# A change to a kernel

A Trainium2 kernel in raw Bass. Each change is traced through the code before it is run; then its result is given, and at the end why.

## The inputs

From the reference program:

~~~python
kernel_name = 'mk_adj_resnorm_d2_adj_r2_df4b3c'
_drawn_inputs = setup_inputs
def setup_inputs(seed: int=0):
    np.random.seed(seed)
    _w = jnp.asarray
    def _rec_inputs():
        import jax
        import jax.numpy as jnp
        _gk = jax.random.key(seed)
        x = -0.0002928 + 1 * jax.random.normal(jax.random.fold_in(_gk, 1), (4096, 256), jnp.float32)
        _a = jax.random.bernoulli(jax.random.fold_in(_gk, 2), 0.00195312, (4096, 4096))
        adj = _a.astype(jnp.int32)
        return (x, adj)
    x, adj = _rec_inputs()
    def _L0_gnn_setup():
        import jax, jax.numpy as jnp
        import numpy as np
        EPS = 1e-08
        key = jax.random.key(seed)
        k1, k2, k3 = jax.random.split(key, 3)
        N, IN_DIM, OUT_DIM = (4096, 256, 256)
        h = jax.random.normal(k1, (N, IN_DIM), dtype=jnp.float32)
        adj = jax.random.randint(k2, (N, N), 0, 2, dtype=jnp.int32)
        W = jax.random.normal(k3, (OUT_DIM, IN_DIM), dtype=jnp.float32) * (1.0 / np.sqrt(IN_DIM))
        return {'h': h, 'adj': adj, 'W': W}
    _L0_gnn_all = _L0_gnn_setup()
    _L0_gnn_in = {k: v for k, v in _L0_gnn_all.items() if k in ('W',)}
    del _L0_gnn_all
    def _L1_gnn_setup():
        import jax, jax.numpy as jnp
        import numpy as np
        N, D_IN, D_OUT = (4096, 256, 256)
        key = jax.random.key(seed)
        ks = jax.random.split(key, 8)
        scale_in = 1.0 / np.sqrt(D_IN)
        scale_cat = 1.0 / np.sqrt(2 * D_OUT)
        return {'x': jax.random.normal(ks[0], (N, D_IN), dtype=jnp.float32), 'adj': jax.random.randint(ks[1], (N, N), 0, 2, dtype=jnp.int32), 'W_self': jax.random.uniform(ks[2], (D_IN, D_OUT), jnp.float32, -scale_in, scale_in), 'b_self': jax.random.uniform(ks[3], (D_OUT,), jnp.float32, -scale_in, scale_in), 'W_nb': jax.random.uniform(ks[4], (D_IN, D_OUT), jnp.float32, -scale_in, scale_in), 'b_nb': jax.random.uniform(ks[5], (D_OUT,), jnp.float32, -scale_in, scale_in), 'W_comb': jax.random.uniform(ks[6], (2 * D_OUT, D_OUT), jnp.float32, -scale_cat, scale_cat), 'b_comb': jax.random.uniform(ks[7], (D_OUT,), jnp.float32, -scale_cat, scale_cat)}
    _L1_gnn_all = _L1_gnn_setup()
    _L1_gnn_in = {k: v for k, v in _L1_gnn_all.items() if k in ('W_self', 'b_self', 'W_nb', 'b_nb', 'W_comb', 'b_comb')}
    del _L1_gnn_all
    return {'x': x, 'adj': adj, 'L0_gnn_W': _L0_gnn_in['W'], 'L1_gnn_W_self': _L1_gnn_in['W_self'], 'L1_gnn_b_self': _L1_gnn_in['b_self'], 'L1_gnn_W_nb': _L1_gnn_in['W_nb'], 'L1_gnn_b_nb': _L1_gnn_in['b_nb'], 'L1_gnn_W_comb': _L1_gnn_in['W_comb'], 'L1_gnn_b_comb': _L1_gnn_in['b_comb']}
def setup_inputs(seed=0):
    import zlib
    import numpy as np
    out = dict(_drawn_inputs(seed))
    spreads = {}
    factors = {'L1_gnn_b_self': 6.224, 'L1_gnn_b_nb': 5.27, 'L1_gnn_b_comb': 3.169}
    for name, (base, spread) in spreads.items():
        noise = np.random.default_rng([zlib.crc32(name.encode()), seed]).standard_normal(out[name].shape)
        drawn = base * np.exp(spread * noise) if base else spread * noise
        out[name] = jnp.asarray(drawn.astype(out[name].dtype))
    for name, factor in factors.items():
        out[name] = (out[name] * factor).astype(out[name].dtype)
    return out
~~~

## The kernel

This version passes the check below. Parts that the changes do not touch are left out, as marked.

~~~python
import concourse.bass as bass
from concourse import mybir
from contextlib import ExitStack
import math
N, D, P = 4096, 256, 128
KD = D // P
NT = N // P
SUB = 4
SW = SUB * P
NS = N // SW
BITS = 8
# ... lines 12 to 18 stand in the diff
EPS_LN = 1e-5
SIM_SCALE = 1024.0
VAL_TOP = 8192.0
X1_SCALE = 2048.0
MASK_ONE = 2.0
EXP_BIAS = -1.0 + 13.0 * math.log(2.0)
def gnn_kernel(nc, x, adj, w0, w_self, b_self, w_nb, b_nb, w_comb, b_comb, out):
    f32, f16, bf16 = mybir.dt.float32, mybir.dt.float16, mybir.dt.bfloat16
    u16, u8, i32 = mybir.dt.uint16, mybir.dt.uint8, mybir.dt.int32
    ALU, ACT, AX = mybir.AluOpType, mybir.ActivationFunctionType, mybir.AxisListType
    ds = bass.ds
    ctx = ExitStack()
    with ctx:
        def sb(name, shape, dt):
            return ctx.enter_context(nc.sbuf_tensor(name, shape, dt))
        def sem(name):
            return ctx.enter_context(nc.semaphore(name))
        X = sb("X", [P, NT, D], f32)
        similar = sb("similar", [P, 2, KD, N], f16)
# ... lines 38 to 47 stand in the diff
        M1 = sb("M1", [P, KD, D], f32)
        M2 = sb("M2", [P, KD, D], f32)
        bias = sb("bias", [P, D], f32)
        ident32 = sb("ident32", [P, P], f32)
# ... lines 52 to 58 stand in the diff
        mixed = sb("mixed", [P, SUB, D], f32)
        minus_half = sb("minus_half", [P, SUB], f32)
# ... lines 61 to 67 stand in the diff
        mean_sum, mean_gap, gap2, squares, mean = (
            sb(n, [P, SUB], f32) for n in ("mean_sum", "mean_gap", "gap2", "squares", "mean"))
        rstd = sb("rstd", [P, SUB], f32)
        stage = sb("stage", [P, SUB, D], f32)
        Wh = words[:, :, :, :].rearrange("p s c w -> p (s c w)").bitcast(f32).rearrange(
            "p (t d) -> p t d", d=D)
        wst = Ph[:, :, :, :].rearrange("p q k w -> p (q k w)").bitcast(f32).rearrange(
# ... lines 75 to 77 left out
        wstT = Pl[:, :, :, :].rearrange("p q k w -> p (q k w)").bitcast(f32).rearrange(
# ... lines 79 to 83 left out
        xT = mask_flat[:, 0:4 * SW].bitcast(f32).rearrange("p (t k n) -> p t k n", t=SUB, k=KD)
        unit = mask_flat[:, 4 * SW:8 * SW].bitcast(f16).rearrange("p (h t d) -> p h t d", h=2, t=SUB)
        mask16 = mask_flat.bitcast(f16).rearrange("p (b w) -> p b w", w=SW)
        mask_pairs = mask_flat.bitcast(f16).rearrange("p (q w) -> p q w", w=2 * SW)
        x1s = values
        late = similar[:, :, :, :].rearrange("p h k n -> p (h k n)").bitcast(f32)
        aggT = late[:, 0:1024].rearrange("p (k n) -> p k n", k=KD)
        x1T = late[:, 1024:2048].rearrange("p (t k n) -> p t k n", t=SUB, k=KD)
        feat = late[:, 2048:3072].rearrange("p (t d) -> p t d", d=D)
        result = late[:, 3072:4096].rearrange("p (t d) -> p t d", d=D)
        ps = ctx.enter_context(nc.psum_tensor("ps", [P, 8, 512], f32))
        ps_flat = ps[:, :, :].rearrange("p b w -> p (b w)")
# ... lines 96 to 101 stand in the diff
        w_t, w_tc = sem("w_transposed"), sem("w_copied")
        bc_done, fused, fused_copied = sem("bias_columns"), sem("weights_fused"), sem("fused_copied")
        xt_done, xt_copied = sem("x_transposed"), sem("x_copied")
        wh_done, wh_copied, sq_done = sem("wh_done"), sem("wh_copied"), sem("squares_done")
        n2_done, rn_done = sem("norm2_done"), sem("rnorm_done")
        unit_hi, unit_done = sem("unit_high"), sem("unit_done")
        ut_done, ut_copied = sem("unit_transposed"), sem("unit_copied")
        top_done, max_done, all_max, scale_done, vscale_done = (
# ... lines 110 to 122 stand in the diff
        deg_sum, deg_max, rdeg_done = sem("deg_sum"), sem("deg_max"), sem("rdeg_done")
        x1_hi, x1_split = sem("x1_high"), sem("x1_split")
        mask_ready, mask_used = sem("mask_ready"), sem("mask_used")
        agg_copied = sem("agg_copied")
        x1t_done, x1t_copied = sem("x1_transposed"), sem("x1t_copied")
        feat_done, feat_b, feat_sum, feat_res = (
            sem("features_done"), sem("features_biased"), sem("features_summed"), sem("features_residual"))
        stored = sem("stored")
        block = ctx.enter_context(nc.Block())
# ... lines 132 to 149 stand in the diff
                sp.wait_ge(ln_done, NS + s + 1)
                sp.dma_start(out[ds(s * SW, SW), :].rearrange("(t p) d -> p t d", p=P),
                             result).then_inc(stored, 16)
            sp.wait_ge(ln_done, NS)
            stage_x1(0)
            with sp.Fori(1, NS) as s:
                sp.wait_ge(x1t_done, s)
# ... lines 157 to 159 left out
            sp.wait_ge(stored, 16 * NS)
        @block.gpsimd
        def _(pool):
            for t in (ident32, ident16, identb, diag2):
# ... lines 164 to 166 left out
            nc.gpsimd.memset(exp_bias[:], EXP_BIAS).then_inc(pool_step, 1)
# ... lines 168 to 181 left out
            with pool.Fori(0, 2 * NS) as at:
                pool.wait_ge(var_done, at + 1)
# ... lines 184 to 186 left out
        def _(pe):
# ... lines 188 to 207 left out
            def transpose_x(g):
                since(pe, xt_copied, g)
                pe.wait_ge(staged, 16 * g + 16)
                for t in range(SUB):
                    for k in range(KD):
                        at = (t * KD + k) * P
# ... lines 214 to 224 left out
            def transpose_unit(g):
                pe.wait_ge(unit_done, g + 1)
                since(pe, ut_copied, g)
                dst = ps_flat[:, 3072:4096].bitcast(f16)
                for h in range(2):
                    for k in range(KD):
                        for t in range(SUB):
                            at = (h * KD + k) * SW + t * P
                            last = nc.tensor.transpose(dst[:, at:at + P], unit[:, h, t, k * P:(k + 1) * P],
                                                       ident16[:])
# ... lines 235 to 239 left out
            with pe.Fori(1, NS - 1) as g:
                transpose_x(g + 1)
                project(g)
                transpose_unit(g - 1)
# ... lines 244 to 274 stand in the diff
                                         start=False, stop=False, skip_group_check=True)
                        last = nc.tensor.matmul(out_ps[:, t, 0:D + 1], lo, row[:, 0:D + 1],
# ... lines 277 to 284 stand in the diff
                                                   row_words[:, t, c * P:(c + 1) * P], identb[:])
                last.then_inc(words_t, 1)
            def attention_tile(s, begin):
                transpose_words(s)
                if begin:
                    pe.wait_ge(ut_copied, NS)
                    pe.wait_ge(vl_done, NS)
                else:
                    attend(s - 1, NC - 1, UNITS - 2)
                pe.wait_ge(words_stored, s + 1)
                similarities(s, 0, 0)
                if not begin:
                    attend(s - 1, NC - 1, UNITS - 1)
                similarities(s, 0, 1)
                for q in range(2, UNITS):
                    similarities(s, 0, q)
                    attend(s, 0, q - 2)
                with pe.Fori(1, NC) as c:
# ... lines 303 to 313 stand in the diff
                for b in range(BITS):
                    pe.wait_ge(mask_ready, BITS * (NC * s + c) + b + 1)
                    for k in range(KD):
                        for h in range(2):
                            jb = NC * b + c
                            at = (LOW if h else 0) + k * P
                            last = nc.tensor.matmul(ps[:, k, :],
                                                    x1s[:, ds(jb, 1), at:at + P].rearrange("p o n -> p (o n)"),
                                                    mask16[:, b, :],
                                                    start=first and b == 0 and h == 0,
                                                    stop=end and b == BITS - 1 and h == 1, skip_group_check=True)
                    last.then_inc(mask_used, 1)
            def transpose_x1(s):
                since(pe, x1t_copied, s)
                pe.wait_ge(staged, 16 * (NS + s + 1))
                for t in range(SUB):
                    for k in range(KD):
                        at = 1024 + (t * KD + k) * P
# ... lines 332 to 347 left out
            def layer_tile(s, begin):
# ... lines 349 to 355 left out
                else:
                    pe.wait_ge(x1_split, NC)
# ... lines 358 to 366 left out
        def _(act):
            def rows(w):
                return w.rearrange("(k p) d -> p k d", p=P)
            for dst, w in ((w0_in, w0), (wself_in, w_self), (wnb_in, w_nb)):
                act.dma_start(dst, rows(w)).then_inc(w_in, 16)
# ... lines 372 to 378 left out
            nc.scalar.copy(wstT[:, 2:6, :], ps[:, 1:3, :].rearrange("p i (k d) -> p (i k) d", k=KD)).then_inc(w_tc, 1)
            act.wait_ge(fused, 1)
            nc.scalar.copy(M1[:, :, :], ps[:, 3, :].rearrange("p (k d) -> p k d", k=KD))
            nc.scalar.copy(M2[:, :, :], ps[:, 4, :].rearrange("p (k d) -> p k d", k=KD)).then_inc(fused_copied, 1)
            def keep_wh(g):
                act.wait_ge(wh_done, g + 1)
                wh = Wh[:, ds(g * SUB, SUB), :]
                nc.scalar.copy(wh, ps_flat[:, 1024:2048].rearrange("p (t d) -> p t d", d=D)).then_inc(wh_copied, 1)
                act.wait_ge(wh_copied, g + 1)
                for t in range(SUB):
                    last = nc.scalar.activation(sign_junk[:, t * D:(t + 1) * D],
                                                Wh[:, ds(g * SUB + t, 1), :].rearrange("p o d -> p (o d)"),
                                                ACT.Square, accum_out=norm2[:, ds(g * SUB + t, 1)])
                last.then_inc(sq_done, 1)
            def keep_unit(g):
                act.wait_ge(ut_done, g + 1)
# ... lines 395 to 408 stand in the diff
            act.wait_ge(x_first, 16)
            stage_x(0)
            act.wait_ge(x_rest, 16)
            stage_x(1)
            stage_x(2)
            keep_wh(0)
            with act.Fori(1, NS - SUB - 1) as g:
                stage_x(g + 2)
                keep_wh(g)
                keep_unit(g - 1)
            with act.Fori(NS - SUB - 1, NS - 2) as g:
# ... lines 420 to 431 stand in the diff
            act.wait_ge(vscale_done, 1)
# ... lines 433 to 464 stand in the diff
                nc.scalar.mul(aggT[:, 0, :], ps[:, 0, :], 1.0 / (MASK_ONE * X1_SCALE)).then_inc(agg_copied, 1)
                act.wait_ge(x1t_done, s + 1)
                nc.scalar.copy(x1T, ps_flat[:, 1024:2048].rearrange("p (t k n) -> p t k n", t=SUB, k=KD)).then_inc(
                    x1t_copied, 1)
        @block.vector
        def _(dve):
            dve.wait_ge(w_t, 1)
            nc.vector.tensor_copy(w0T, ps[:, 0, :].rearrange("p (k d) -> p k d", k=KD))
            dve.wait_ge(wc_in, 16 * 6)
            dve.wait_ge(consts, 1)
            for k in range(2 * KD):
                last = nc.vector.tensor_scalar(bcast[:, k, :], ident32[:], 0.0, bcol[:, k:k + 1], ALU.mult, ALU.add)
            last.then_inc(bc_done, 1)
            dve.wait_ge(fused, 1)
            nc.vector.tensor_tensor(out=bias[:], in0=ps[:, 5, 0:D], in1=bcomb_in, op=ALU.add).then_inc(
                fused_copied, 1)
            nc.vector.memset(values[:, :, D:D + 2], 1.0)
            def copy_xt(g):
                dve.wait_ge(xt_done, g + 1)
                since(dve, wh_done, g)
                nc.vector.tensor_copy(xT, ps_flat[:, 0:1024].rearrange("p (t k n) -> p t k n", t=SUB, k=KD)).then_inc(
                    xt_copied, 1)
            def guard_norms(g):
                dve.wait_ge(sq_done, g + 1)
                since(dve, unit_done, g)
                nc.vector.tensor_scalar(rnorm[:], norm2[:, ds(g * SUB, SUB)], EPS_SIM, 1.0 / SIM_SCALE ** 2,
                                        ALU.add, ALU.mult).then_inc(n2_done, 1)
            def split_units(g):
                dve.wait_ge(rn_done, g + 1)
                since(dve, ut_done, g)
                for t in range(SUB):
                    row = Wh[:, ds(g * SUB + t, 1), :].rearrange("p o d -> p (o d)")
                    last = nc.vector.tensor_scalar(unit[:, 0, t, :], row, rnorm[:, t:t + 1], None, ALU.mult)
                last.then_inc(unit_hi, 1)
                dve.wait_ge(unit_hi, g + 1)
                for t in range(SUB):
                    row = Wh[:, ds(g * SUB + t, 1), :].rearrange("p o d -> p (o d)")
# ... lines 502 to 550 stand in the diff
            nc.vector.tensor_reduce(out=big[:, 0:1], in_=norm2[:], op=ALU.max, axis=AX.X).then_inc(top_done, 1)
            dve.wait_ge(top_done, 1)
            nc.vector.tensor_scalar(big[:, 0:1], big[:, 0:1], EPS_SIM, None, ALU.add).then_inc(max_done, 1)
            dve.wait_ge(scale_done, 1)
            nc.vector.tensor_scalar(big[:, 2:3], big[:, 2:3], VAL_TOP, None, ALU.mult)
            nc.vector.tensor_scalar(big[:, 3:4], big[:, 3:4], 1.0 / VAL_TOP, None, ALU.mult).then_inc(vscale_done, 1)
            dve.wait_ge(vscale_done, 1)
            with dve.Fori(0, NS) as g:
                dve.wait_ge(vh_done, g + 1)
                nc.vector.scalar_tensor_tensor(values[:, ds(g * SUB, SUB), LOW:LOW + D], Wh[:, ds(g * SUB, SUB), :],
                                               big[:, 2:3], values[:, ds(g * SUB, SUB), 0:D],
# ... lines 562 to 587 stand in the diff
                since(dve, ln_done, s)
                nc.vector.reciprocal(rsum[:], out_ps[:, :, D]).then_inc(rs_done, 1)
                dve.wait_ge(rs_done, s + 1)
                nc.vector.tensor_scalar(rsum[:], rsum[:], big[:, 3:4], None, ALU.mult).then_inc(rs_scaled, 1)
                dve.wait_ge(rs_scaled, s + 1)
                for t in range(SUB):
                    row = X[:, ds(SUB * s + t, 1), :].rearrange("p o d -> p (o d)")
                    last = nc.vector.scalar_tensor_tensor(mixed[:, t, :], out_ps[:, t, 0:D], rsum[:, t:t + 1], row,
                                                          ALU.mult, ALU.add)
                last.then_inc(attn_read, 1)
            def moments_of(tiles, at):
                since(dve, ln_done, at)
# ... lines 600 to 602 left out
                dve.wait_ge(st_done, at + 1)
                even, odd = stats[:, :, 0:3], stats[:, :, 3:6]
                nc.vector.tensor_tensor(out=mean_sum[:], in0=even[:, :, 1], in1=odd[:, :, 1], op=ALU.add)
                nc.vector.tensor_tensor(out=mean_gap[:], in0=even[:, :, 1], in1=odd[:, :, 1], op=ALU.subtract)
                nc.vector.tensor_tensor(out=squares[:], in0=even[:, :, 2], in1=odd[:, :, 2],
                                        op=ALU.add).then_inc(parts_done, 1)
                dve.wait_ge(parts_done, 2 * at + 1)
                nc.vector.tensor_scalar(mean[:], mean_sum[:], 0.5, None, ALU.mult)
                nc.vector.tensor_tensor(out=gap2[:], in0=mean_gap[:], in1=mean_gap[:], op=ALU.mult)
                nc.vector.tensor_scalar(squares[:], squares[:], 1.0 / D, EPS_LN, ALU.mult, ALU.add).then_inc(
                    parts_done, 1)
                dve.wait_ge(parts_done, 2 * at + 2)
                nc.vector.scalar_tensor_tensor(rstd[:], gap2[:], 0.25, squares[:], ALU.mult, ALU.add).then_inc(
                    var_done, 1)
            def normalise(dst, tiles, at):
                dve.wait_ge(rstd_done, at + 1)
                for t in range(SUB):
                    last = nc.vector.tensor_scalar(dst(t), tiles(t), mean[:, t:t + 1], rstd[:, t:t + 1],
                                                   ALU.subtract, ALU.mult)
                last.then_inc(ln_done, 1)
            def x_tile(s):
# ... lines 624 to 659 stand in the diff
                    if not begin:
# ... lines 661 to 670 stand in the diff
            nc.vector.reciprocal(rdeg[:], rdeg[:]).then_inc(rdeg_done, 1)
            dve.wait_ge(masked, UPS * NS)
            unpack_late(0, 0, True)
# ... lines 674 to 678 left out
            Xc = X[:, :, :].rearrange("p (b c) d -> p c b d", c=NC)
            x1c = x1s[:, :, :].rearrange("p (b c) d -> p c b d", c=NC)
            for c in range(NC):
                nc.vector.tensor_scalar(x1c[:, c, :, 0:D], Xc[:, c, :, :], X1_SCALE, None, ALU.mult).then_inc(x1_hi, 1)
                dve.wait_ge(x1_hi, c + 1)
                nc.vector.scalar_tensor_tensor(x1c[:, c, :, LOW:LOW + D], Xc[:, c, :, :], X1_SCALE,
                                               x1c[:, c, :, 0:D], ALU.mult, ALU.subtract).then_inc(x1_split, 1)
            def keep_aggregate(s):
                dve.wait_ge(mask_used, BITS * NC * (s + 1))
                since(dve, feat_done, s)
                nc.vector.tensor_scalar(aggT[:, 1, :], ps[:, 1, :], 1.0 / (MASK_ONE * X1_SCALE), None,
                                        ALU.mult).then_inc(agg_copied, 1)
            def finish_features(s):
                dve.wait_ge(feat_done, s + 1)
                since(dve, ln_done, NS + s)
                nc.vector.tensor_tensor(out=feat, in0=ps[:, 4:8, 0:D],
                                        in1=bias[:].rearrange("p (o d) -> p o d", o=1).broadcast_to([P, SUB, D]),
                                        op=ALU.add).then_inc(feat_b, 1)
# ... lines 697 to 703 left out
                nc.vector.scalar_tensor_tensor(feat, feat, 0.0, X[:, ds(SUB * s, SUB), :],
                                               ALU.max, ALU.add).then_inc(feat_res, 1)
# ... lines 706 to 738 left out
~~~

## The check

Each version is built for the chip and then run in the instruction-level simulator with its race detector on. The run must end, and the outputs must be finite and agree with the reference within bounds. A version can fail by a data race, a semaphore race, a deadlock, NaN or inf, wrong values, a read of memory that it has not written, or a refusal by the build. The simulator fills memory that was never written with NaN and refuses most reads of bytes that still belong to an earlier tile. The race detector takes semaphore waits and drains, with what follows from them, as order. Queue order serves between TensorE's matmuls and transposes, except in the row-tile case below; on another engine it does not order a compute instruction's write after an earlier compute instruction's read, whatever the distance. It also counts as data races, when nothing orders them, two engines on one PSUM bank and 32-partition quadrant, reads included; two matmuls from different row tiles of one tiling mode into one bank and quadrant; and two Pool instructions in which different Q7 cores both read or both write the same 16 partitions, the cores being counted from each operand's start partition. A wait on an engine's compute instruction covers its earlier compute instructions. Most reads of SBUF or PSUM bytes last written under another tensor's name are refused, padding included.

## Change 1, to the kernel above

~~~diff
--- before.py
+++ after.py
@@ -12,7 +12,7 @@
 NC = NT // BITS
 UNITS = BITS // 2
 UPS = NC * UNITS
-HALF = N // 2
+QUARTER = N // 4
 VW = 2 * D + 2
 LOW = D + 2
 EPS_SIM = 1e-8
@@ -38,10 +38,11 @@
         values = sb("values", [P, NT, VW], f16)
         words = sb("words", [P, NS, NC, SW], u16)
         mask = sb("mask", [P, BITS, SW], u16)
-        adj_in = sb("adj_in", [P, 2, HALF], i32)
-        bits = sb("bits", [P, 2, HALF], bf16)
-        pair = sb("pair", [P, 2, 2, SW], bf16)
-        quad = sb("quad", [P, 2, SW], bf16)
+        adj_in = sb("adj_in", [P, 2, QUARTER], i32)
+        bits = sb("bits", [P, 2, QUARTER], bf16)
+        pair = sb("pair", [P, 2, SW], bf16)
+        exps_split = sb("exps_split", [P, 2, 2, SUB, 2, P], f16)
+        mirror_in = sb("mirror_in", [P, 2, 2, SUB, 2, P], f16)
         row_words = sb("row_words", [P, SUB, SW], bf16)
         Ph = sb("Ph", [P, UNITS, 2, SW], f16)
         Pl = sb("Pl", [P, UNITS, 2, SW], f16)
@@ -52,7 +53,7 @@
         ident16 = sb("ident16", [P, P], f16)
         identb = sb("identb", [P, P], bf16)
         diag2 = sb("diag2", [P, P], f16)
-        sign_junk = sb("sign_junk", [P, HALF], u8)
+        sign_junk = sb("sign_junk", [P, QUARTER], u8)
         bcol = sb("bcol", [P, 2 * KD], f32)
         norm2 = sb("norm2", [P, NT], f32)
         rnorm = sb("rnorm", [P, SUB], f32)
@@ -61,7 +62,7 @@
         plus_half = sb("plus_half", [P, 1], f32)
         big = sb("big", [P, 4], f32)
         exp_bias = sb("exp_bias", [P, 1], f32)
-        degree = sb("degree", [P, NT, 2], f32)
+        degree = sb("degree", [P, NT, 4], f32)
         rdeg = sb("rdeg", [P, NT], f32)
         rsum = sb("rsum", [P, SUB], f32)
         stats = sb("stats", [P, SUB, 6], f32)
@@ -96,6 +97,7 @@
         sim_ps = [ps_flat[:, 0:1024], ps_flat[:, 1024:2048]]
         word_ps = sim_ps[0].bitcast(bf16)
         out_ps = ps[:, 4:8, :]
+        kept = nc.dram_tensor("kept_exps", (NS, NC, NS, P, SUB, 2, P), f16, kind="Internal").ap()
         x_first, x_rest, w_in, wc_in = sem("x_first"), sem("x_rest"), sem("w_in"), sem("wc_in")
         consts, staged, ln_done = sem("consts"), sem("staged"), sem("layernorm_done")
         pool_step = sem("pool_step")
@@ -110,13 +112,14 @@
             sem("row_max_done"), sem("max_done"), sem("all_max"), sem("scale_done"), sem("vscale_done"))
         vh_done, vl_done = sem("values_high"), sem("values_low")
         adj_ready = [sem("adj_ready0"), sem("adj_ready1")]
-        bits_done = [sem("bits_done0"), sem("bits_done1")]
-        deg_done = [sem("deg_done0"), sem("deg_done1")]
-        pairs_done, quads_done, row_words_done = sem("pairs_done"), sem("quads_done"), sem("row_words_done")
+        bits_done, deg_done = sem("bits_done"), sem("deg_done")
+        pairs_done, sums_done = sem("pairs_done"), sem("sums_done")
+        kept_done = {b: sem(f"kept_done{b}") for b in range(1, NS)}
+        mirror_ready = {b: sem(f"mirror_ready{b}") for b in range(NS - 1)}
         words_t, words_stored = sem("words_transposed"), sem("words_stored")
         unpacked, diag_done = sem("unpacked"), sem("diag_done")
-        sims, exps, masked, highs, lows, attended = (
-            sem("sims"), sem("exps"), sem("masked"), sem("highs"), sem("lows"), sem("attended"))
+        sims, exps, highs, lows, masked, attended = (
+            sem("sims"), sem("exps"), sem("highs"), sem("lows"), sem("masked"), sem("attended"))
         rs_done, rs_scaled, attn_read = sem("rsum_done"), sem("rsum_scaled"), sem("attn_read")
         st_done, parts_done, var_done, rstd_done = (
             sem("stats_done"), sem("moment_parts"), sem("variance_done"), sem("rstd_done"))
@@ -132,18 +135,68 @@
         def since(eng, s, v):
             if not (isinstance(v, int) and v <= 0):
                 eng.wait_ge(s, v)
+        def pair_of(k):
+            return UNITS - 1 - k % UNITS
+        def computed(s, k):
+            return [kk for kk in range(2) if 2 * pair_of(k) + kk >= s]
+        def mirrored(s, k):
+            return [kk for kk in range(2) if 2 * pair_of(k) + kk < s]
+        def units_computed(s):
+            return sum(1 for k in range(UNITS) if computed(s, k))
+        def computed_before(s, c, k):
+            return NC * sum(units_computed(i) for i in range(s)) + units_computed(s) * c + k
+        def unit_at(s, c, k):
+            return UPS * s + UNITS * c + k
+        def quarter(tile, r):
+            return 4 * tile + r + 1
         @block.sync
         def _(sp):
             xv = x.rearrange("(t p) d -> p t d", p=P)
             sp.dma_start(X[:, 0:SUB, :], xv[:, 0:SUB, :]).then_inc(x_first, 16)
             sp.dma_start(X[:, SUB:NT, :], xv[:, SUB:NT, :]).then_inc(x_rest, 16)
-            for h in range(2):
-                sp.dma_start(adj_in[:, h, :], adj[0:P, h * HALF:(h + 1) * HALF]).then_inc(adj_ready[h], 16)
-            with sp.Fori(1, NT) as t:
-                for h in range(2):
-                    sp.wait_ge(bits_done[h], t)
-                    sp.dma_start(adj_in[:, h, :], adj[ds(t * P, P), h * HALF:(h + 1) * HALF]).then_inc(
-                        adj_ready[h], 16)
+            def load_adj(tile, r):
+                sp.dma_start(adj_in[:, r % 2, :],
+                             adj[ds(tile * P, P), r * QUARTER:(r + 1) * QUARTER]).then_inc(adj_ready[r % 2], 16)
+            def next_adj(tile, r):
+                sp.wait_ge(bits_done, quarter(tile, r))
+                load_adj(tile if r < 2 else tile + 1, (r + 2) % 4)
+            load_adj(0, 0)
+            load_adj(0, 1)
+            with sp.Fori(0, SUB) as t:
+                for r in range(4):
+                    next_adj(t, r)
+            def load_mirror(s, c, k):
+                for kk in mirrored(s, k):
+                    b = 2 * pair_of(k) + kk
+                    since(sp, sims, unit_at(s, c, k) - 1)
+                    sp.wait_ge(kept_done[s], 16 * NC * s)
+                    sp.dma_start(mirror_in[:, k % 2, kk, :, :, :],
+                                 kept[b, ds(c, 1), s, :, :, :, :].rearrange("o p t h n -> (o p) t h n")).then_inc(
+                                     mirror_ready[b], 16)
+            def keep_exps(s, c, k):
+                for kk in computed(s, k):
+                    b = 2 * pair_of(k) + kk
+                    if b > s:
+                        sp.wait_ge(lows, computed_before(s, c, k) + 1)
+                        sp.dma_start(kept[s, :, b, :, ds(c, 1), :, :].rearrange("t p o h n -> p t (o h n)"),
+                                     exps_split[:, k % 2, kk, :, :, :].rearrange("p t h n -> p t (h n)")).then_inc(
+                                         kept_done[b], 16)
+            def traffic(s, c):
+                end = isinstance(c, int) and c == NC - 1
+                for k in range(UNITS):
+                    if k + 2 < UNITS:
+                        load_mirror(s, c, k + 2)
+                    elif not end:
+                        load_mirror(s, c + 1, k - 2)
+                    elif s + 1 < NS:
+                        load_mirror(s + 1, 0, k - 2)
+                    if s + 1 < NS and not (s + 2 == NS and end and k >= 2):
+                        next_adj(SUB * (s + 1) + c, k)
+                    keep_exps(s, c, k)
+            for s in range(NS):
+                with sp.Fori(0, NC - 1) as c:
+                    traffic(s, c)
+                traffic(s, NC - 1)
             def stage_x1(s):
                 sp.dma_start(stage[:, :, :], X[:, ds(s * SUB, SUB), :]).then_inc(staged, 16)
             def store(s):
@@ -244,31 +297,39 @@
             project(NS - 1)
             transpose_unit(NS - 2)
             transpose_unit(NS - 1)
-            def similarities(s, c, q):
-                n = UPS * s + UNITS * c + q
-                since(pe, lows, n - 1)
-                for kk in range(2):
-                    jb = NC * (2 * q + kk) + c
-                    terms = [(hj, hi, k) for hj, hi in ((0, 0), (0, 1), (1, 0)) for k in range(KD)]
-                    for i, (hj, hi, k) in enumerate(terms):
-                        last = nc.tensor.matmul(sim_ps[q % 2][:, kk * SW:(kk + 1) * SW],
-                                                similar[:, hj, k, ds(jb * P, P)],
-                                                similar[:, hi, k, ds(s * SW, SW)],
+            def similarities(s, c, k):
+                n = unit_at(s, c, k)
+                since(pe, masked, n - 1)
+                for kk in mirrored(s, k):
+                    b = 2 * pair_of(k) + kk
+                    pe.wait_ge(mirror_ready[b], 16 * (NC * (s - b - 1) + c + 1))
+                    dst = sim_ps[k % 2][:, kk * SW:(kk + 1) * SW].bitcast(f16)
+                    for h in range(2):
+                        for t in range(SUB):
+                            at = h * SW + t * P
+                            last = nc.tensor.transpose(dst[:, at:at + P], mirror_in[:, k % 2, kk, t, h, :], ident16[:])
+                for kk in computed(s, k):
+                    jb = NC * (2 * pair_of(k) + kk) + c
+                    terms = [(hj, hi, d) for hj, hi in ((0, 0), (0, 1), (1, 0)) for d in range(KD)]
+                    for i, (hj, hi, d) in enumerate(terms):
+                        last = nc.tensor.matmul(sim_ps[k % 2][:, kk * SW:(kk + 1) * SW],
+                                                similar[:, hj, d, ds(jb * P, P)],
+                                                similar[:, hi, d, s * SW:(s + 1) * SW],
                                                 start=(i == 0), stop=(i == len(terms) - 1))
                 last.then_inc(sims, 1)
-            def attend(s, c, q):
-                n = UPS * s + UNITS * c + q
-                first = isinstance(c, int) and c == 0 and q == 0
-                end = isinstance(c, int) and c == NC - 1 and q == UNITS - 1
-                pe.wait_ge(lows, n + 1)
+            def attend(s, c, k):
+                n = unit_at(s, c, k)
+                first = isinstance(c, int) and c == 0 and k == 0
+                end = isinstance(c, int) and c == NC - 1 and k == UNITS - 1
+                pe.wait_ge(masked, n + 1)
                 if first:
                     since(pe, attn_read, s)
                 for kk in range(2):
-                    jb = NC * (2 * q + kk) + c
+                    jb = NC * (2 * pair_of(k) + kk) + c
                     row = values[:, ds(jb, 1), :].rearrange("p o w -> p (o w)")
                     for t in range(SUB):
-                        hi = Ph[:, q, kk, t * P:(t + 1) * P]
-                        lo = Pl[:, q, kk, t * P:(t + 1) * P]
+                        hi = Ph[:, k, kk, t * P:(t + 1) * P]
+                        lo = Pl[:, k, kk, t * P:(t + 1) * P]
                         nc.tensor.matmul(out_ps[:, t, 0:D + 1], hi, row[:, 0:D + 1],
                                          start=first and kk == 0, stop=False, skip_group_check=True)
                         nc.tensor.matmul(out_ps[:, t, 0:D], hi, row[:, LOW:LOW + D],
@@ -277,8 +338,8 @@
                                                 start=False, stop=end and kk == 1, skip_group_check=True)
                 last.then_inc(attended, 1)
             def transpose_words(s):
-                pe.wait_ge(row_words_done, SUB * s + SUB)
-                since(pe, lows, UPS * s - 1)
+                pe.wait_ge(sums_done, 3 * SUB * (s + 1))
+                since(pe, masked, UPS * s - 1)
                 for t in range(SUB):
                     for c in range(NC):
                         last = nc.tensor.transpose(word_ps[:, c * SW + t * P:c * SW + (t + 1) * P],
@@ -303,11 +364,10 @@
                     for q in range(UNITS):
                         similarities(s, c, q)
                         attend(s, c - 1 if q < 2 else c, (q - 2) % UNITS)
-            attention_tile(0, True)
-            with pe.Fori(1, NS) as s:
-                attention_tile(s, False)
-            for q in (UNITS - 2, UNITS - 1):
-                attend(NS - 1, NC - 1, q)
+            for s in range(NS):
+                attention_tile(s, s == 0)
+            for k in (UNITS - 2, UNITS - 1):
+                attend(NS - 1, NC - 1, k)
             def aggregate(s, c):
                 first = isinstance(c, int) and c == 0
                 end = isinstance(c, int) and c == NC - 1
@@ -395,14 +455,13 @@
                 nc.scalar.copy(similar[:, :, :, ds(g * SW, SW)].rearrange("p h k n -> p (h k) n"),
                                ps_flat[:, 3072:4096].bitcast(f16).rearrange("p (a n) -> p a n", a=2 * KD)).then_inc(
                                    ut_copied, 1)
-            def count_degree(tile, h, squared=None):
-                act.wait_ge(bits_done[h], tile + 1)
+            def count_degree(tile, r, squared=None):
+                act.wait_ge(bits_done, quarter(tile, r))
                 act.wait_ge(sq_done, NS if squared is None else squared)
-                since(act, deg_done[0], tile + (1 if h else 0))
-                since(act, deg_done[1], tile)
-                nc.scalar.activation(sign_junk[:], bits[:, h, :], ACT.Sign,
-                                     accum_out=degree[:, ds(tile, 1), h:h + 1].rearrange("p o h -> p (o h)")
-                                     ).then_inc(deg_done[h], 1)
+                since(act, deg_done, quarter(tile, r) - 1)
+                nc.scalar.activation(sign_junk[:], bits[:, r % 2, :], ACT.Sign,
+                                     accum_out=degree[:, ds(tile, 1), r:r + 1].rearrange("p o h -> p (o h)")
+                                     ).then_inc(deg_done, 1)
             def stage_x(g):
                 since(act, xt_done, g)
                 act.dma_start(stage[:, :, :], X[:, ds(g * SUB, SUB), :]).then_inc(staged, 16)
@@ -420,12 +479,12 @@
                 stage_x(g + 2)
                 keep_wh(g)
                 keep_unit(g - 1)
-                for h in range(2):
-                    count_degree(g - (NS - SUB - 1), h, g + 1)
+                for r in range(4):
+                    count_degree(g - (NS - SUB - 1), r, g + 1)
             keep_wh(NS - 2)
             keep_unit(NS - 3)
-            for h in range(2):
-                count_degree(SUB - 1, h, NS - 1)
+            for r in range(4):
+                count_degree(SUB - 1, r, NS - 1)
             keep_wh(NS - 1)
             keep_unit(NS - 2)
             keep_unit(NS - 1)
@@ -433,32 +492,39 @@
             with act.Fori(0, NS) as g:
                 nc.scalar.activation(values[:, ds(g * SUB, SUB), 0:D], Wh[:, ds(g * SUB, SUB), :], ACT.Copy,
                                      scale=big[:, 2:3]).then_inc(vh_done, 1)
-            def unit_exps(s, c, q):
-                n = UPS * s + UNITS * c + q
-                act.wait_ge(sims, n + 1)
-                nc.scalar.activation(sim_ps[q % 2], sim_ps[q % 2], ACT.Exp, bias=exp_bias[:],
-                                     scale=1.0 / SIM_SCALE ** 2).then_inc(exps, 1)
-                act.wait_ge(masked, n + 1)
-                since(act, attended, n - (UNITS - 1))
-                nc.scalar.copy(Ph[:, q, :, :].rearrange("p k w -> p (k w)"), sim_ps[q % 2]).then_inc(highs, 1)
-            def iteration(s, c, pack):
-                for q in range(UNITS):
-                    unit_exps(s, c, q)
-                    if pack and q % 2:
-                        count_degree(SUB * (s + 1) + c, q // 2)
-            def exps_tile(s, pack):
+            def unit_exps(s, c, k):
+                kks = computed(s, k)
+                if not kks:
+                    return
+                f = computed_before(s, c, k)
+                z = sim_ps[k % 2][:, kks[0] * SW:2 * SW]
+                act.wait_ge(sims, unit_at(s, c, k) + 1)
+                nc.scalar.activation(z, z, ACT.Exp, bias=exp_bias[:], scale=1.0 / SIM_SCALE ** 2).then_inc(exps, 1)
+                act.wait_ge(exps, f + 1)
+                since(act, masked, unit_at(s, c, k) - 1)
+                for sp_, cp in (((s, c),) if k >= 2 else ((s, c - 1),)):
+                    if isinstance(cp, int) and cp < 0:
+                        sp_, cp = s - 1, NC - 1
+                    if sp_ >= 0:
+                        for kk in computed(sp_, k + 2):
+                            b = 2 * pair_of(k + 2) + kk
+                            if b > sp_:
+                                act.wait_ge(kept_done[b], 16 * (NC * sp_ + cp + 1))
+                nc.scalar.copy(exps_split[:, k % 2, kks[0]:2, :, 0, :].rearrange("p k t n -> p (k t) n"),
+                               z.rearrange("p (t n) -> p t n", n=P)).then_inc(highs, 1)
+            def iteration(s, c):
+                for k in range(UNITS):
+                    unit_exps(s, c, k)
+                    if s + 1 < NS:
+                        count_degree(SUB * (s + 1) + c, k)
+            for s in range(NS):
                 act.wait_ge(words_t, s + 1)
-                if isinstance(s, int) and s == 0:
+                if s == 0:
                     act.wait_ge(vl_done, NS)
-                nc.scalar.copy(words[:, ds(s, 1), :, :].rearrange("p o c w -> p (o c w)"), word_ps).then_inc(
-                    words_stored, 1)
-                iteration(s, 0, pack)
+                nc.scalar.copy(words[:, s, :, :].rearrange("p c w -> p (c w)"), word_ps).then_inc(words_stored, 1)
+                iteration(s, 0)
                 with act.Fori(1, NC) as c:
-                    iteration(s, c, pack)
-            exps_tile(0, True)
-            with act.Fori(1, NS - 1) as s:
-                exps_tile(s, True)
-            exps_tile(NS - 1, False)
+                    iteration(s, c)
             with act.Fori(0, NS) as s:
                 act.wait_ge(mask_used, BITS * NC * (s + 1))
                 since(act, feat_done, s)
@@ -502,49 +568,48 @@
                     last = nc.vector.scalar_tensor_tensor(unit[:, 1, t, :], row, rnorm[:, t:t + 1],
                                                           unit[:, 0, t, :], ALU.mult, ALU.subtract)
                 last.then_inc(unit_done, 1)
-            def take_bits(tile, h):
-                dve.wait_ge(adj_ready[h], 16 * tile + 16)
-                since(dve, deg_done[h], tile)
-                since(dve, pairs_done, 2 * tile)
-                for r in range(BITS // 2):
-                    last = nc.vector.tensor_scalar(bits[:, h, r * SW:(r + 1) * SW], adj_in[:, h, r * SW:(r + 1) * SW],
-                                                   0, float(2 ** (BITS // 2 * h + r)), ALU.is_gt, ALU.mult)
-                last.then_inc(bits_done[h], 1)
-            def sum_bits(tile, h):
-                dve.wait_ge(bits_done[h], tile + 1)
-                since(dve, quads_done, 2 * tile)
-                nc.vector.tensor_tensor(out=pair[:, h, :, :].rearrange("p a w -> p (a w)"),
-                                        in0=bits[:, h, 0:HALF // 2], in1=bits[:, h, HALF // 2:HALF],
-                                        op=ALU.add).then_inc(pairs_done, 1)
-                dve.wait_ge(pairs_done, 2 * tile + h + 1)
-                since(dve, row_words_done, tile)
-                nc.vector.tensor_tensor(out=quad[:, h, :], in0=pair[:, h, 0, :], in1=pair[:, h, 1, :],
-                                        op=ALU.add).then_inc(quads_done, 1)
-            def join_halves(s, t):
+            def pack(tile, r):
+                m = quarter(tile, r)
+                dve.wait_ge(adj_ready[r % 2], 16 * (2 * tile + r // 2) + 16)
+                since(dve, deg_done, m - 2)
+                since(dve, pairs_done, m - 2)
+                for i in range(2):
+                    last = nc.vector.tensor_scalar(bits[:, r % 2, i * SW:(i + 1) * SW],
+                                                   adj_in[:, r % 2, i * SW:(i + 1) * SW],
+                                                   0, float(2 ** (2 * r + i)), ALU.is_gt, ALU.mult)
+                last.then_inc(bits_done, 1)
+                dve.wait_ge(bits_done, m)
+                since(dve, sums_done, 3 * tile + r - 1)
+                nc.vector.tensor_tensor(out=pair[:, r % 2, :], in0=bits[:, r % 2, 0:SW],
+                                        in1=bits[:, r % 2, SW:2 * SW], op=ALU.add).then_inc(pairs_done, 1)
+                dve.wait_ge(pairs_done, m)
+            def add_pair(s, t, r):
                 tile = SUB * s + t
-                dve.wait_ge(quads_done, 2 * tile + 2)
-                since(dve, words_t, s)
-                nc.vector.tensor_tensor(out=row_words[:, ds(t, 1), :].rearrange("p o w -> p (o w)"),
-                                        in0=quad[:, 0, :], in1=quad[:, 1, :], op=ALU.add).then_inc(row_words_done, 1)
-            def pack(s, t, step):
-                if step % 2 == 0:
-                    take_bits(SUB * s + t, step // 2)
-                else:
-                    sum_bits(SUB * s + t, step // 2)
-                    if step == 3:
-                        join_halves(s, t)
+                if r == 0:
+                    return
+                if r == 1:
+                    since(dve, words_t, s)
+                row = row_words[:, ds(t, 1), :].rearrange("p o w -> p (o w)")
+                if r > 1:
+                    dve.wait_ge(sums_done, 3 * tile + r - 1)
+                nc.vector.tensor_tensor(out=row, in0=pair[:, 0, :] if r == 1 else row, in1=pair[:, r % 2, :],
+                                        op=ALU.add).then_inc(sums_done, 1)
             copy_xt(0)
             with dve.Fori(0, NS - SUB - 1) as g:
                 copy_xt(g + 1)
                 guard_norms(g)
                 split_units(g)
-            with dve.Fori(NS - SUB - 1, NS - 1) as g:
+            def group_and_words(g):
                 copy_xt(g + 1)
-                for step in range(4):
-                    pack(0, g - (NS - SUB - 1), step)
-                    if step == 1:
+                for r in range(4):
+                    pack(g - (NS - SUB - 1), r)
+                    add_pair(0, g - (NS - SUB - 1), r)
+                    if r == 1:
                         guard_norms(g)
                 split_units(g)
+            group_and_words(NS - SUB - 1)
+            with dve.Fori(NS - SUB, NS - 1) as g:
+                group_and_words(g)
             guard_norms(NS - 1)
             split_units(NS - 1)
             dve.wait_ge(sq_done, NS)
@@ -562,26 +627,45 @@
                                                ALU.mult, ALU.subtract).then_inc(vl_done, 1)
             def unpack(s, c):
                 since(dve, masked, UPS * s + UNITS * c)
-                w = words[:, ds(s, 1), ds(c, 1), :].rearrange("p o a w -> p (o a w)")
+                w = words[:, s, ds(c, 1), :].rearrange("p a w -> p (a w)")
                 for b in range(BITS):
                     last = nc.vector.tensor_scalar(mask[:, b, :], w, 14 - b, 0x4000,
                                                    ALU.logical_shift_left, ALU.bitwise_and)
                 last.then_inc(unpacked, 1)
                 dve.wait_ge(unpacked, NC * s + c + 1)
-                own = mask16[:, ds(s, 1), ds(c * P, P)].rearrange("p o n -> p (o n)")
+                own = mask16[:, s, ds(c * P, P)]
                 nc.vector.tensor_tensor(out=own, in0=own, in1=diag2[:], op=ALU.max).then_inc(diag_done, 1)
                 dve.wait_ge(diag_done, NC * s + c + 1)
-            def unit_mask(s, c, q):
-                n = UPS * s + UNITS * c + q
-                dve.wait_ge(exps, n + 1)
-                nc.vector.tensor_tensor(out=sim_ps[q % 2], in0=sim_ps[q % 2], in1=mask_pairs[:, q, :],
-                                        op=ALU.mult).then_inc(masked, 1)
-            def unit_low(s, c, q):
-                n = UPS * s + UNITS * c + q
-                dve.wait_ge(highs, n + 1)
-                nc.vector.tensor_tensor(out=Pl[:, q, :, :].rearrange("p k w -> p (k w)"), in0=sim_ps[q % 2],
-                                        in1=Ph[:, q, :, :].rearrange("p k w -> p (k w)"),
+            def unit_low(s, c, k):
+                kks = computed(s, k)
+                if not kks:
+                    return
+                dve.wait_ge(highs, computed_before(s, c, k) + 1)
+                split = exps_split[:, k % 2, kks[0]:2, :, :, :].rearrange("p k t h n -> p (k t) h n")
+                z = sim_ps[k % 2][:, kks[0] * SW:2 * SW].rearrange("p (t n) -> p t n", n=P)
+                nc.vector.tensor_tensor(out=split[:, :, 1, :], in0=z, in1=split[:, :, 0, :],
                                         op=ALU.subtract).then_inc(lows, 1)
+            def unit_mask(s, c, k):
+                n = unit_at(s, c, k)
+                since(dve, attended, n - (UNITS - 1))
+                if mirrored(s, k):
+                    dve.wait_ge(sims, n + 1)
+                for kk in mirrored(s, k):
+                    exps_t = sim_ps[k % 2][:, kk * SW:(kk + 1) * SW].bitcast(f16)
+                    for h, dst in enumerate((Ph, Pl)):
+                        last = nc.vector.tensor_tensor(out=dst[:, k, kk, :], in0=exps_t[:, h * SW:(h + 1) * SW],
+                                                       in1=mask16[:, 2 * pair_of(k) + kk, :], op=ALU.mult)
+                kks = computed(s, k)
+                if kks:
+                    dve.wait_ge(lows, computed_before(s, c, k) + 1)
+                    b = 2 * pair_of(k)
+                    m = mask16[:, b + kks[0]:b + 2, :].rearrange("p k (t n) -> p (k t) n", n=P)
+                    split = exps_split[:, k % 2, kks[0]:2, :, :, :].rearrange("p k t h n -> p (k t) h n")
+                    for h, dst in enumerate((Ph, Pl)):
+                        last = nc.vector.tensor_tensor(
+                            out=dst[:, k, kks[0]:2, :].rearrange("p k (t n) -> p (k t) n", n=P),
+                            in0=split[:, :, h, :], in1=m, op=ALU.mult)
+                last.then_inc(masked, 1)
             def read_attention(s):
                 dve.wait_ge(attended, UPS * (s + 1))
                 since(dve, attn_read, s)
@@ -624,36 +708,27 @@
                 return lambda t: X[:, ds(SUB * s + t, 1), :].rearrange("p o d -> p (o d)")
             def mixed_tile(t):
                 return mixed[:, t, :]
-            def first_iteration(s, finish, packs):
-                unpack_at(s, 0)
-                for q in range(UNITS):
-                    unit_mask(s, 0, q)
-                    if packs:
-                        pack(s + 1, 0, q)
-                    unit_low(s, 0, q)
-                    if finish and q == 0:
+            def iteration(s, c, finish):
+                unpack(s, c)
+                for k in range(UNITS):
+                    unit_low(s, c, k)
+                    if s + 1 < NS:
+                        pack(SUB * (s + 1) + c, k)
+                    unit_mask(s, c, k)
+                    if s + 1 < NS:
+                        add_pair(s + 1, c, k)
+                    if finish and k == 0:
                         read_attention(s - 1)
-                    if finish and q == 1:
+                    if finish and k == 1:
                         dve.wait_ge(attn_read, s)
                         moments_of(mixed_tile, s - 1)
-                    if finish and q == 3:
+                    if finish and k == 3:
                         normalise(x_tile(s - 1), mixed_tile, s - 1)
-            def unpack_at(s, c):
+            for s in range(NS):
                 dve.wait_ge(words_stored, s + 1)
-                unpack(s, c)
-            def softmax_tile(s, finish, packs):
-                first_iteration(s, finish, packs)
+                iteration(s, 0, s > 0)
                 with dve.Fori(1, NC) as c:
-                    unpack(s, c)
-                    for q in range(UNITS):
-                        unit_mask(s, c, q)
-                        if packs:
-                            pack(s + 1, c, q)
-                        unit_low(s, c, q)
-            softmax_tile(0, False, True)
-            with dve.Fori(1, NS - 1) as s:
-                softmax_tile(s, True, True)
-            softmax_tile(NS - 1, True, False)
+                    iteration(s, c, False)
             def unpack_late(s, c, begin):
                 w = words[:, ds(s, 1), ds(c, 1), :].rearrange("p o a w -> p (o a w)")
                 for b in range(BITS):
@@ -661,10 +736,8 @@
                         dve.wait_ge(mask_used, BITS * (NC * s + c - 1) + b + 1)
                     nc.vector.tensor_scalar(mask[:, b, :], w, 14 - b, 0x4000,
                                             ALU.logical_shift_left, ALU.bitwise_and).then_inc(mask_ready, 1)
-            dve.wait_ge(deg_done[0], NT)
-            dve.wait_ge(deg_done[1], NT)
-            nc.vector.tensor_tensor(out=rdeg[:], in0=degree[:, :, 0], in1=degree[:, :, 1], op=ALU.add).then_inc(
-                deg_sum, 1)
+            dve.wait_ge(deg_done, 4 * NT)
+            nc.vector.tensor_reduce(out=rdeg[:], in_=degree[:], op=ALU.add, axis=AX.X).then_inc(deg_sum, 1)
             dve.wait_ge(deg_sum, 1)
             nc.vector.tensor_scalar(rdeg[:], rdeg[:], 1.0, None, ALU.max).then_inc(deg_max, 1)
             dve.wait_ge(deg_max, 1)
~~~

### Trace

1. The diff in order, with NC=4, UNITS=4, UPS=16, NS=8, SW=512.
   - `QUARTER`=1024 replaces `HALF`.
   - `adj_in`, `bits`, `pair`, `sign_junk` shrink, `quad` goes, `exps_split` and `mirror_in` arrive, `degree` gets 4 columns.
   - A DRAM tensor `kept` is added.
   - Semaphores `bits_done`, `deg_done`, `sums_done`, `kept_done[1..7]`, `mirror_ready[0..6]` are added or merged.
   - Helpers `pair_of`, `computed`, `mirrored`, `computed_before` are added.
   - The sync queue gets quarter loads, `load_mirror`, `keep_exps`, `traffic`.
   - TensorE: `similarities` transposes mirrored blocks into banks 0-3, and `attend` and `transpose_words` change waits.
   - ScalarE: `count_degree` by quarters, and `unit_exps` writes `exps_split`.
   - VectorE: `pack`, `add_pair`, `unit_low`, `unit_mask`, and one reduce for degree.

2. Space, in bytes per partition. Removed: `adj_in` 8192, `bits` 4096, `pair` 2048, `quad` 2048, `sign_junk` 1024. Added: `exps_split` 8192, `mirror_in` 8192, `degree` 256. The net is -768. `sign_junk[:, t*D:(t+1)*D]` ends at 1024, exactly the new size. The aliases on left-out lines cannot be checked.

3. Adjacency loads. Does each wait name the right load? Quarter (tile, r) is load number `2*tile + r//2` of its parity, and `pack` waits `16 * (2 * tile + r // 2) + 16`. For (0,2) that is 32. `next_adj(0,0)` waits bits_done 1 and loads (0,2), so the slot is free and one load per semaphore is in flight. The last loads are (31,2) and (31,3), issued at s=6, c=3, k=0 and 1; k=2, 3 are skipped there. This closes.

4. `pair` and `row_words`. Each tile gives three `sums_done`. Writing pair[0] at r=2 needs the r=1 sum, count 3·tile+1, which is `3 * tile + r - 1`. At r=0 it needs the previous tile's r=2 sum, 3·tile-1: matched. At r=1 it needs 3·tile: matched. The in-place add at r=3 waits 3·tile+2. The row is not overwritten early, since r=1 waits `words_t` ≥ s. `float(2 ** (2 * r + i))` gives bit b for column block b; sums reach 255, exact in bf16. `transpose_words` waits 12(s+1), the full count.

5. Can the prologue deadlock? At g=3 VectorE issues pack(0,0), pack(0,1) and `guard_norms(3)`, then pack(0,2) waits deg_done 1. ScalarE reaches `count_degree(0, 0, 4)` after keep_wh(3) and keep_unit(2), which depend on projection 3 and unit 2, both fed by earlier VectorE work. At g=6 the count for tile 3 comes after keep_wh(6) and keep_unit(5), with the same shape. No cycle.

6. Mirror layout. The write puts E[j=(b,c,p), i=(s,t,n)] at kept[s,t,b,p,c,h,n]. The read in tile s' of block b' takes kept[b',c',s',p,t,h,n], that is j=(s',t,p), i=(b',c',n). The transpose puts n on partitions and p on columns, which is what block jb=4b'+c' needs, since the three product terms are symmetric under swapping i and j. Each f16 destination is 1024 elements, one 2 KiB bank, in aligned pairs. Closed.

7. Mirror timing. `load_mirror` waits `sims` ≥ n-1, so unit n-2, the former user of `mirror_in[k%2]`, has been transposed. `kept_done[s]` ≥ 16·4·s is the total for tiles 0..s-1. At s=7, c=0, k=0 (b=6) the load sits in traffic(6,3) at k=2; it needs the keep of block 7, from k=0 of the same trip, already issued. At tile 5, k=1, it needs block 5, kept at k=1 of traffic(4,3), issued before k=3. No cycle. `mirror_ready[b]` counts 4(s-b-1)+c+1, as waited.

8. PSUM reuse. `since(pe, masked, n - 1)` covers unit n-2, including ScalarE's copy and VectorE's subtract, because computed units mask only after `lows`. In a mixed pair the Exp touches only bank kk=1 while VectorE may read bank kk=0. Closed.

9. Reuse of `exps_split`. Writer: ScalarE's `nc.scalar.copy(exps_split[:, k % 2, kks[0]:2, :, 0, :]...)`, then VectorE's low half. Readers: `unit_low`, `unit_mask`, and the DMA in `keep_exps`, which increments `kept_done[b]`. VectorE's read is covered by `masked` ≥ n-1. Is the DMA's read always covered? The wait names only unit n-2: `for kk in computed(sp_, k + 2)`.

10. By hand at s=0: at (0,1,k=1) the former unit is (0,0,3), pair 0, block 1 kept, wait kept_done[1] ≥ 16. At (0,0,3) the wait is for `computed(0, 5)`, pair 2, blocks 4 and 5. Each keep is waited two units later. At s=1, unit 3 is computed for block 1, so it still runs its wait on blocks 4 and 5. Both tiles are covered.

11. At s=2: `computed(2, 3)` has pair 0, blocks 0 and 1, both below 2, so it is empty. `unit_exps(2, 0, 3)` takes `if not kks: return` and never waits on kept_done[4] or kept_done[5]. The next writer of slot 1 is unit (2,1,1). Its wait loop goes over `computed(2, 3)`, empty again, so no `kept_done` wait is issued. It then overwrites slot 1, which the DMA from unit (2,0,1), for kept blocks 4 and 5, still reads.

12. Does another wait order them? Before that copy ScalarE waits `sims`, `exps`, `masked`, and at k=2 kept_done[6] and [7]. The sync queue waits only `kept_done[2]` ≥ 128 for tile 2's mirrors, which counts tiles 0 and 1. `lows` gates the DMA's start, not its end. Later DMAs on that queue (adjacency, mirrors) feed `bits_done` and `sims`, but the Trainium skill's page "DMA: Bandwidth & Descriptors" states that completion is not FIFO per issuing engine and that ordering comes from the full completion semaphore. Nothing orders the read before the write.

13. The same gap recurs at s=3 (unit 3 empty) and at s=4, 5, where unit 2 is also empty: slot 0 with blocks 6 and 7 goes from (4,0,0) to (4,1,0) unwaited. The total waited before mirror reads stays correct, so the missing order is on the SBUF source, not on `kept`.

14. Remaining places: `degree` has four columns, reduced after deg_done 128, all written. The `attend` order k=0..3 matches `Ph[:, k, kk]`, and `unit_mask` waits `attended` n-3 before rewriting that slot. The new VectorE operations have at most one PSUM input. Nothing found here comes earlier.

15. Weighing: steps 11 and 12 give an unordered DMA read against a ScalarE write of `exps_split`, independent of schedule in that no semaphore ever covers it. It is first met in tile 2, c=1, k=1. No build fault, deadlock or numeric fault was found before it. The forecast is a data race.

Verdict before the run: it fails with a data race (chance of passing: 4 in 100).

### Result

The version passed the check.

## Why change 1 passed

A near version failed with a data race:

~~~text
RaceCondition: Single-core race (core 0)
READ(kept_exps) without proper synchronization with prior op WRITE(kept_exps) that updates kept_done1 to 64, but this READ only waited on kept_done1 >= 48. Both are SDMA packets (numbered per (queue, engine) ring, over the whole run, in the order their producers registered them): prior is packets on HWDGE queue of SP (qSPDynamicHW) engines 0,1,2,3,4,5,6,7,8,9,10,11,12,13,14,15 (#63 on engine 0); current is packets on HWDGE queue of SP (qSPDynamicHW) engines 0,1,2,3,4,5,6,7,8,9,10,11,12,13,14,15 (#67 on engine 0): same ring (engine 0), but no packet from #63 up to (not including) #67 carries DM [cut]
[cut]
~~~

From that version to this one:

~~~diff
--- before.py
+++ after.py
@@ -170,6 +170,5 @@
                     b = 2 * pair_of(k) + kk
                     since(sp, sims, unit_at(s, c, k) - 1)
-                    if isinstance(c, int) and c == 0:
-                        sp.wait_ge(kept_done[s], 16 * NC * s)
+                    sp.wait_ge(kept_done[s], 16 * NC * s)
                     sp.dma_start(mirror_in[:, k % 2, kk, :, :, :],
                                  kept[b, ds(c, 1), s, :, :, :, :].rearrange("o p t h n -> (o p) t h n")).then_inc(
~~~

The easiest places to break are the `kept` round trip and the reuse of `exps_split`.

A mirror read takes `kept[b, ds(c, 1), s, ...]`, while each keep writes `kept[s, :, b, :, ds(c, 1), ...]`, so any read needs all four keeps of that block pair. `sp.wait_ge(kept_done[s], 16 * NC * s)` now stands before every load. The near version waited only when `c` was the integer 0. Tile 1 mirrors only at k=3, loaded from `traffic(1, c)` with a loop register or 3, so that wait was never issued. Hence 64 was needed and only 48 covered, likely through ScalarE's own `kept_done` waits. The message shows that the shared ring did not order the write before the read.

Reuse of `exps_split` is a read before a write. The DMA page says that when a later descriptor completes, an earlier one in that queue and engine has finished reading, and that the increment is strongly ordered. Keeps and adjacency loads span 128 partitions, so all 16 engines. Before unit (2,1,1), ScalarE at (2,1,0) waits `kept_done[3]` ≥ 144, raised by keep (2,0,2), issued after keep (2,0,1). In tile 4, `count_degree` at (4,0,3) and (4,1,0) waits, through `bits_done` and `adj_ready`, for loads issued after keeps (4,0,0) and (4,0,1).

On a chip. No chip run of this version is shown, and a pass in the simulator leaves that open.

The trace in hindsight. Step 12 went wrong: "Nothing orders the read before the write." It listed `kept_done[6]` and `kept_done[7]` but missed the wait at (2,1,0), where `computed(2, 2)` holds block 3 and ScalarE waits `kept_done[3]` ≥ 144. It then dismissed later loads with "completion is not FIFO per issuing engine". That page's example is a later one-engine DMA beside an earlier sixteen-engine one. Here both use all 16, and the page's guarantee for earlier reads applies.

Step 11 is right that unit (2,1,1) issues no `kept_done` wait of its own, but its end, that the DMA "still reads" slot 1, is false for the same reason. Step 13 repeats the error. For slot 0 in tile 4, `next_adj(20, 1)` is issued after keep (4,0,0), and `act.wait_ge(bits_done, quarter(tile, r))` at (4,0,3) covers it. For slot 1, `next_adj(20, 2)` follows keep (4,0,1) and is covered at (4,1,0). Step 15 then called an absent order certain.

Step 7 rightly closed the `kept` reads by `kept_done[s]`, the risk that the near run shows. The byte sum of step 2 is right.

To carry over. When a buffer that a DMA reads is rewritten, look also for waits on later DMAs of the same queue that use the same engines: their completion covers the earlier read. A DMA that reads what another wrote in DRAM must still come after a wait from which that write's completion follows, as it does from the full count, on every trip; a test such as `isinstance(c, int)` is false for a loop register.
